# dense12: last five layer-1 batches kept in SBUF for layer 2, with load/store renumbering and the layer-2 high-part copy shared between ScalarE and VectorE

A Trainium2 kernel in raw Bass, reviewed for correctness before it was run.

## The reference

~~~python
import numpy as np
import jax
import jax.numpy as jnp
def _softmax(x, axis=-1):
    return jax.nn.softmax(x, axis=axis)
def _gelu(x):
    return jax.nn.gelu(x, approximate=True)
def _silu(x):
    return jax.nn.silu(x)
def _sigmoid(x):
    return jax.nn.sigmoid(x)
def _layernorm(x, axis=-1, eps=1e-05):
    m = jnp.mean(x, axis=axis, keepdims=True)
    v = jnp.var(x, axis=axis, keepdims=True)
    return (x - m) / jnp.sqrt(v + eps)
def _scatter_add(tgt, idx, src, axis=0):
    return tgt.at[idx].add(src)
def _segment_sum(src, seg, n):
    return jax.ops.segment_sum(src, seg, n)
kernel_name = 'mk_gnn_resnorm_d2_gnn_r64_f189a7'
def setup_inputs(seed: int=0):
    np.random.seed(seed)
    _w = jnp.asarray
    def _rec_inputs():
        import jax
        import jax.numpy as jnp
        _gk = jax.random.key(seed)
        x = -0.0003713 + 1 * jax.random.normal(jax.random.fold_in(_gk, 1), (50000, 256), jnp.float32)
        src = jax.random.randint(jax.random.fold_in(_gk, 2), (12500,), 0, 50000, jnp.int32)
        dst = jax.random.randint(jax.random.fold_in(_gk, 3), (12500,), 0, 50000, jnp.int32)
        _o = jnp.argsort(dst, stable=True)
        src = src[_o]
        dst = dst[_o]
        edge_attr_256 = 0.000133148 + 1.00009 * jax.random.normal(jax.random.fold_in(_gk, 12), (12500, 256), jnp.float32)
        edge_attr_256_n2 = 0.000133148 + 1.00009 * jax.random.normal(jax.random.fold_in(_gk, 13), (12500, 256), jnp.float32)
        edge_type_2 = jax.random.randint(jax.random.fold_in(_gk, 15), (12500,), 0, 2, jnp.int32)
        return (x, src, dst, edge_attr_256, edge_attr_256_n2, edge_type_2)
    x, src, dst, edge_attr_256, edge_attr_256_n2, edge_type_2 = _rec_inputs()
    def _L0_gnn_setup():
        import jax, jax.numpy as jnp
        import numpy as np
        N, E, H = (50000, 6250, 256)
        EPS = 1e-05
        def _bn(h, g, b):
            mean = h.mean(0)
            var = h.var(0)
            return (h - mean) * jax.lax.rsqrt(var + EPS) * g + b
        key = jax.random.key(seed)
        ks = jax.random.split(key, 12)
        s = 1.0 / np.sqrt(H)
        return {'x': jax.random.normal(ks[0], (N, H), jnp.float32), 'edge_index': jax.random.randint(ks[1], (2, E), 0, N, jnp.int32), 'edge_attr': jax.random.normal(ks[2], (E, H), jnp.float32), 'bases': jax.random.normal(ks[3], (E, H), jnp.float32), 'W_pre': jax.random.normal(ks[4], (H, H), jnp.float32) * s, 'b_pre': jnp.zeros((H,), jnp.float32), 'W1': jax.random.normal(ks[5], (H, H), jnp.float32) * s, 'b1': jnp.zeros((H,), jnp.float32), 'g1': jnp.ones((H,), jnp.float32), 'be1': jnp.zeros((H,), jnp.float32), 'W2': jax.random.normal(ks[6], (H, H), jnp.float32) * s, 'b2': jnp.zeros((H,), jnp.float32), 'g2': jnp.ones((H,), jnp.float32), 'be2': jnp.zeros((H,), jnp.float32)}
    _L0_gnn_all = _L0_gnn_setup()
    _L0_gnn_in = {k: v for k, v in _L0_gnn_all.items() if k in ('W_pre', 'b_pre', 'W1', 'b1', 'g1', 'be1', 'W2', 'b2', 'g2', 'be2')}
    del _L0_gnn_all
    def _L1_gnn_setup():
        import jax, jax.numpy as jnp
        import numpy as np
        N_NODES = 10000
        N_EDGES = 5000
        D = 256
        D_OUT = 256
        NUM_REL = 2
        key = jax.random.key(seed)
        ks = jax.random.split(key, 16)
        s = 1.0 / np.sqrt(D)
        inp = {}
        inp['feat'] = jax.random.normal(ks[0], (N_NODES, D), dtype=jnp.float32)
        inp['src'] = jax.random.randint(ks[1], (N_EDGES,), 0, N_NODES, dtype=jnp.int32)
        inp['dst'] = jax.random.randint(ks[2], (N_EDGES,), 0, N_NODES, dtype=jnp.int32)
        inp['rel'] = jax.random.randint(ks[3], (N_EDGES,), 0, NUM_REL, dtype=jnp.int32)
        inp['W_rel'] = jax.random.normal(ks[4], (NUM_REL, D, D), dtype=jnp.float32) * s
        inp['b_rel'] = jax.random.normal(ks[5], (NUM_REL, D), dtype=jnp.float32) * s
        inp['W_ih'] = jax.random.normal(ks[6], (4 * D, D), dtype=jnp.float32) * s
        inp['b_ih'] = jax.random.normal(ks[7], (4 * D,), dtype=jnp.float32) * s
        inp['b_hh'] = jax.random.normal(ks[8], (4 * D,), dtype=jnp.float32) * s
        h = D // 2
        inp['W1'] = jax.random.normal(ks[9], (h, D), dtype=jnp.float32) * s
        inp['b1'] = jax.random.normal(ks[10], (h,), dtype=jnp.float32) * s
        inp['W2'] = jax.random.normal(ks[11], (h, h), dtype=jnp.float32) * (1.0 / np.sqrt(h))
        inp['b2'] = jax.random.normal(ks[12], (h,), dtype=jnp.float32) * (1.0 / np.sqrt(h))
        inp['W3'] = jax.random.normal(ks[13], (D_OUT, h), dtype=jnp.float32) * (1.0 / np.sqrt(h))
        inp['b3'] = jax.random.normal(ks[14], (D_OUT,), dtype=jnp.float32) * (1.0 / np.sqrt(h))
        return inp
    _L1_gnn_all = _L1_gnn_setup()
    _L1_gnn_in = {k: v for k, v in _L1_gnn_all.items() if k in ('W_rel', 'b_rel', 'W_ih', 'b_ih', 'b_hh', 'W1', 'b1', 'W2', 'b2', 'W3', 'b3')}
    del _L1_gnn_all
    return {'x': x, 'src': src, 'dst': dst, 'edge_attr_256': edge_attr_256, 'edge_attr_256_n2': edge_attr_256_n2, 'edge_type_2': edge_type_2, 'L0_gnn_W_pre': _L0_gnn_in['W_pre'], 'L0_gnn_b_pre': _L0_gnn_in['b_pre'], 'L0_gnn_W1': _L0_gnn_in['W1'], 'L0_gnn_b1': _L0_gnn_in['b1'], 'L0_gnn_g1': _L0_gnn_in['g1'], 'L0_gnn_be1': _L0_gnn_in['be1'], 'L0_gnn_W2': _L0_gnn_in['W2'], 'L0_gnn_b2': _L0_gnn_in['b2'], 'L0_gnn_g2': _L0_gnn_in['g2'], 'L0_gnn_be2': _L0_gnn_in['be2'], 'L1_gnn_W_rel': _L1_gnn_in['W_rel'], 'L1_gnn_b_rel': _L1_gnn_in['b_rel'], 'L1_gnn_W_ih': _L1_gnn_in['W_ih'], 'L1_gnn_b_ih': _L1_gnn_in['b_ih'], 'L1_gnn_b_hh': _L1_gnn_in['b_hh'], 'L1_gnn_W1': _L1_gnn_in['W1'], 'L1_gnn_b1': _L1_gnn_in['b1'], 'L1_gnn_W2': _L1_gnn_in['W2'], 'L1_gnn_b2': _L1_gnn_in['b2'], 'L1_gnn_W3': _L1_gnn_in['W3'], 'L1_gnn_b3': _L1_gnn_in['b3']}
def reference(x, src, dst, edge_attr_256, edge_attr_256_n2, edge_type_2, L0_gnn_W_pre, L0_gnn_b_pre, L0_gnn_W1, L0_gnn_b1, L0_gnn_g1, L0_gnn_be1, L0_gnn_W2, L0_gnn_b2, L0_gnn_g2, L0_gnn_be2, L1_gnn_W_rel, L1_gnn_b_rel, L1_gnn_W_ih, L1_gnn_b_ih, L1_gnn_b_hh, L1_gnn_W1, L1_gnn_b1, L1_gnn_W2, L1_gnn_b2, L1_gnn_W3, L1_gnn_b3):
    import jax
    import jax.numpy as jnp
    def _L0_gnn_ref(x, edge_index, edge_attr, bases, W_pre, b_pre, W1, b1, g1, be1, W2, b2, g2, be2):
        import jax, jax.numpy as jnp
        import numpy as np
        N, E, H = (50000, 6250, 256)
        EPS = 1e-05
        def _bn(h, g, b):
            mean = h.mean(0)
            var = h.var(0)
            return (h - mean) * jax.lax.rsqrt(var + EPS) * g + b
        src_idx, dst_idx = (edge_index[0], edge_index[1])
        edge_feat = jax.nn.gelu((x[src_idx] + edge_attr) @ W_pre + b_pre, approximate=False) * bases
        aggr = jax.ops.segment_sum(edge_feat, dst_idx, num_segments=N)
        y = x + aggr
        h = jnp.maximum(_bn(y @ W1 + b1, g1, be1), 0.0)
        h = jnp.maximum(_bn(h @ W2 + b2, g2, be2), 0.0)
        return y + h
    def _L1_gnn_ref(feat, src, dst, rel, W_rel, b_rel, W_ih, b_ih, b_hh, W1, b1, W2, b2, W3, b3):
        import jax, jax.numpy as jnp
        import numpy as np
        N_NODES = 10000
        N_EDGES = 5000
        D = 256
        D_OUT = 256
        NUM_REL = 2
        n_nodes = feat.shape[0]
        S = feat[src]
        def edge_nn(x, W, b):
            h = jax.nn.relu(x @ W.T + b)
            return jax.nn.relu(h @ W.T + b)
        msgs = jnp.zeros_like(S)
        for r in range(W_rel.shape[0]):
            msgs = jnp.where((rel == r)[:, None], edge_nn(S, W_rel[r], b_rel[r]), msgs)
        agg = jax.ops.segment_sum(msgs, dst, num_segments=n_nodes)
        gates = agg @ W_ih.T + b_ih + b_hh
        i, f, g, o = jnp.split(gates, 4, axis=-1)
        c = jax.nn.sigmoid(i) * jnp.tanh(g)
        hn = jax.nn.sigmoid(o) * jnp.tanh(c)
        x = jax.nn.relu(hn @ W1.T + b1)
        x = jax.nn.relu(x @ W2.T + b2)
        return x @ W3.T + b3
    edge_index = jnp.stack([src, dst])
    x = _layernorm(x + _L0_gnn_ref(x, edge_index, edge_attr_256, edge_attr_256_n2, L0_gnn_W_pre, L0_gnn_b_pre, L0_gnn_W1, L0_gnn_b1, L0_gnn_g1, L0_gnn_be1, L0_gnn_W2, L0_gnn_b2, L0_gnn_g2, L0_gnn_be2), axis=-1)
    x = _layernorm(x + _L1_gnn_ref(x, src, dst, edge_type_2, L1_gnn_W_rel, L1_gnn_b_rel, L1_gnn_W_ih, L1_gnn_b_ih, L1_gnn_b_hh, L1_gnn_W1, L1_gnn_b1, L1_gnn_W2, L1_gnn_b2, L1_gnn_W3, L1_gnn_b3), axis=-1)
    return x
_drawn_inputs = setup_inputs
def setup_inputs(seed=0):
    import zlib
    import numpy as np
    out = dict(_drawn_inputs(seed))
    spreads = {'L0_gnn_b_pre': (0.0, 0.423),
     'L0_gnn_b1': (0.0, 0.8),
     'L0_gnn_g1': (1.0, 0.2),
     'L0_gnn_be1': (0.0, 0.317),
     'L0_gnn_b2': (0.0, 0.8),
     'L0_gnn_g2': (1.0, 0.2),
     'L0_gnn_be2': (0.0, 0.1)}
    factors = {'L1_gnn_W_rel': 3.206,
     'L1_gnn_b_rel': 8.0,
     'L1_gnn_W_ih': 2.732,
     'L1_gnn_b_ih': 8.0,
     'L1_gnn_b_hh': 8.0,
     'L1_gnn_W1': 2.715}
    for name, (base, spread) in spreads.items():
        noise = np.random.default_rng([zlib.crc32(name.encode()), seed]).standard_normal(out[name].shape)
        drawn = base * np.exp(spread * noise) if base else spread * noise
        out[name] = jnp.asarray(drawn.astype(out[name].dtype))
    for name, factor in factors.items():
        out[name] = (out[name] * factor).astype(out[name].dtype)
    return out
~~~

## The kernel before

This version passed the check below.

Parts that the change does not touch are left out, as marked.

~~~python
from contextlib import ExitStack, contextmanager
import numpy as np
import concourse.bass as bass
from concourse import mybir
F32 = mybir.dt.float32
F32R = mybir.dt.float32r
I32 = mybir.dt.int32
U8 = mybir.dt.uint8
ALU = mybir.AluOpType
ACT = mybir.ActivationFunctionType
P = 128
F = 256
C = F // P
J = 4
B = J * P
EPS = 1e-5
NO_NODE = -5.0
REL, IH, M1, M2, M3, NBLK = 0, 8, 20, 22, 23, 25
GATES = 3
GATE_ROWS = (0, 2, 3)
COLS = 40
class Shapes:
# ... lines 23 to 69 left out
def edges0(nc, A, K, S):
    with ExitStack() as c:
        used = c.enter_context(stage_semaphores(nc))
        def sb(name, shape, dt=F32):
            return c.enter_context(nc.sbuf_tensor(name, shape, dt))
        def sem(name):
            used.append(nc.alloc_semaphore(name))
# ... lines 77 to 110 left out
        pT = [c.enter_context(nc.psum_tensor(f"pT{n}", [P, C, B], F32)) for n in range(2)]
        pU = c.enter_context(nc.psum_tensor("pU", [P, C, B], F32))
        pS = c.enter_context(nc.psum_tensor("pS", [P, J, F], F32))
# ... lines 114 to 132 left out
        EB = S.EB
        @block.sync
        def _(sp):
# ... lines 136 to 173 left out
            sp.wait_ge(need_done, 1)
            sp.dma_start(A["need"].rearrange("(n o) -> n o", o=1), need[:]).then_inc(need_kept, 16)
            sp.dma_start(A["passed"].rearrange("(n o) -> n o", o=1), passed[:]).then_inc(need_kept, 16)
            sp.wait_ge(need_kept, 32)
            sp.dma_start(K.need[:], A["need"].rearrange("(o n) -> o n", o=1)).then_inc(need_kept, 16)
            sp.dma_start(K.passed[:], A["passed"].rearrange("(o n) -> o n", o=1)).then_inc(need_kept, 16)
            sp.wait_ge(need_kept, 64)
# ... lines 181 to 184 left out
            sp.wait_ge(lo_done, EB - 1)
            sp.dma_start(rows, A["rows"]).then_inc(wm_full, 16)
        @block.gpsimd
        def _(pool):
            bound = pool.to_reg(S.N - 1)
            def gather(k):
                if k >= 3:
                    pool.wait_ge(turned, k - 2)
                for j in range(J):
                    t = k * J + j
# ... lines 195 to 213 left out
        def _(pe):
            def turn(k):
# ... lines 216 to 218 left out
                for cc in range(C):
                    for j in range(J):
                        last = pe.transpose(pT[k % 2][:, cc, j * P:(j + 1) * P], edge[:, k % 3, j, cc * P:(cc + 1) * P],
                                            K.ident[:])
                last.then_inc(turned, 1)
            def dense(k):
                pe.wait_ge(lo_done, k + 1)
# ... lines 226 to 233 left out
            def back(k):
                pe.wait_ge(scanned, k + 1)
                if k >= 1:
                    pe.wait_ge(kept, k)
                for j in range(J):
                    for cc in range(C):
# ... lines 240 to 261 left out
            for ic in range(C):
                last = mm3(pe, pU[:, 0, 0:P], (wm_h[:, ic], wm_l[:, ic]), (hid_h[:, ic], hid_l[:, ic]), ic == 0, ic == C - 1)
            last.then_inc(product, 1)
            pe.wait_ge(mlp_done, 2)
            mm3(pe, pU[:, 0, 0:P], (wm_h[:, M2 - M1], wm_l[:, M2 - M1]), (a1h, a1l), True, True).then_inc(product, 1)
            pe.wait_ge(mlp_done, 3)
            w3_h, w3_l = (w[:, M3 - M1:M3 - M1 + C].rearrange("p b o -> p (b o)") for w in (wm_h, wm_l))
            mm3(pe, pU[:, 0, 0:F], (a1h, a1l), (w3_h, w3_l), True, True).then_inc(product, 1)
        @block.scalar
        def _(act):
            def copy(n):
                at = slice(n * S.piece, (n + 1) * S.piece if n < EB - 1 else S.N)
                act.dma_start(A["y"][at, :], A["x"][at, :]).then_inc(K.copied, 16)
            def hi(k):
                act.wait_ge(added, k + 1)
                if k >= 1:
                    act.wait_ge(u_done, k)
                act.activation(e_h[:], attr[:, k % 4], ACT.Copy).then_inc(hi_done, 1)
            def gelu(k):
                act.wait_ge(u_done, k + 1)
# ... lines 282 to 288 left out
            def keep(k):
                act.wait_ge(backed, k + 1)
                act.activation(K.sums[:, k * J:(k + 1) * J], pS[:], ACT.Copy).then_inc(kept, 1)
            copy(0)
            copy(1)
# ... lines 294 to 308 left out
            act.activation(cell_t[:], cell[:], ACT.Tanh).then_inc(gates_on, 1)
            act.wait_ge(product, 1)
            act.activation(a1[:], pU[:, 0, 0:P], ACT.Relu, bias=K.m_b[:, 0:1]).then_inc(relu_done, 1)
            act.wait_ge(product, 2)
            act.activation(a1[:], pU[:, 0, 0:P], ACT.Relu, bias=K.m_b[:, 1:2]).then_inc(relu_done, 1)
        @block.vector
        def _(dve):
# ... lines 316 to 322 left out
            def add(k):
                dve.wait_ge(turned, k + 1)
                dve.wait_ge(attr_full[k % 4], 16 * (k // 4 + 1))
                dve.tensor_tensor(out=attr[:, k % 4], in0=pT[k % 2][:], in1=attr[:, k % 4], op=ALU.add).then_inc(added, 1)
            def lo(k):
                dve.wait_ge(hi_done, k + 1)
                dve.tensor_tensor(out=e_l[:], in0=attr[:, k % 4], in1=e_h[:].bitcast(F32),
                                  op=ALU.subtract).then_inc(lo_done, 1)
# ... lines 331 to 334 left out
            def sums(k):
                dve.wait_ge(msg_done, k + 1)
                if k == 0:
                    dve.wait_ge(cont_full, 16)
                else:
                    dve.wait_ge(scanned, k)
                for cc in range(C):
                    start = msg[:, (k - 1) % 3, cc, B - 1:B] if k else 0.0
                    last = dve.tensor_tensor_scan(msg[:, k % 3, cc], cont[:, k * B:(k + 1) * B], msg[:, k % 3, cc], start,
                                                  ALU.mult, ALU.add)
# ... lines 345 to 368 left out
            then(dve.tensor_tensor(out=pick[:], in0=pick[:], in1=differs[:], op=ALU.mult))
            dve.tensor_tensor(out=K.target[:], in0=pick[:], in1=slot_f[:], op=ALU.add)
            then(dve.tensor_copy(end[:], end_i[:]))
            then(dve.tensor_scalar(out=starts_in[:], in0=first_i[:], scalar1=end[:, 0:1], scalar2=None, op0=ALU.is_lt))
            then(dve.tensor_reduce(out=count[:], in_=starts_in[:], axis=mybir.AxisListType.X, op=ALU.add))
            then(dve.tensor_scalar(out=need[:], in0=count[:], scalar1=1.0, scalar2=None, op0=ALU.max))
            then(dve.tensor_scalar(out=begin[:], in0=begin_i[:], scalar1=float(S.last_node), scalar2=None, op0=ALU.min))
            then(dve.tensor_copy(last_dst[:], last_i[:]))
# ... lines 377 to 393 left out
            dve.memset(K.ones[:].bitcast(F32), 1.0)
            then(dve.memset(K.rows[:].bitcast(F32), 0.0))
            then(dve.tensor_scalar(out=keep_l[:], in0=K.part[0:4], scalar1=2.0, scalar2=None, op0=ALU.is_ge))
            then(dve.tensor_scalar(out=keep_h[:], in0=K.part[0:4], scalar1=2.0, scalar2=None, op0=ALU.is_lt))
# ... lines 398 to 401 left out
            for r, mark in ((0, even), (1, odd)):
                then(dve.scalar_tensor_tensor(out=rows[:, 0], in0=pU[0:4, 1, r * F:(r + 1) * F], scalar=mark[:, 0:1],
                                              in1=rows[:, 0], op0=ALU.mult, op1=ALU.add))
            then(dve.tensor_copy(rows_h.bitcast(F32R), rows))
            then(dve.tensor_tensor(out=rows_l, in0=rows, in1=rows_h, op=ALU.subtract))
            then(dve.tensor_scalar(out=rows_l, in0=rows_l, scalar1=keep_l[:, 0:1], scalar2=None, op0=ALU.mult))
            for n in range(2):
                then(dve.scalar_tensor_tensor(out=K.rows[0:4, n], in0=rows_h[:, n], scalar=keep_h[:, 0:1],
                                              in1=rows_l[:, n], op0=ALU.mult, op1=ALU.add))
            dve.wait_ge(gates_on, 3)
# ... lines 412 to 418 left out
            for n in range(2):
                dve.wait_ge(relu_done, n + 1)
                then(dve.tensor_copy(a1h, a1[:]))
                dve.tensor_tensor(out=a1l, in0=a1[:], in1=a1h.bitcast(F32), op=ALU.subtract).then_inc(mlp_done, 1)
            dve.wait_ge(product, 3)
            then(dve.tensor_tensor(out=K.base[:], in0=pU[:, 0, 0:F], in1=K.b3[:], op=ALU.add))
def node_rows(t, S):
    full = t[0:(S.NB - 1) * B, :].rearrange("(n p j) f -> n p (j f)", p=P, j=J)
    def at(k):
        if isinstance(k, int) and k == S.NB - 1:
            return t[S.last_node:S.N, :].rearrange("(p j) f -> p (j f)", j=J)
        return full[bass.ds(k, 1)].rearrange("o p f -> (o p) f")
    return at
def bn_stats_of(dve, out, psum, tail, S):
    if tail:
        psum = psum.rearrange("p (j q) -> p j q", j=J)[:, :, S.dup:P]
    return dve.bn_stats(out, psum)
def bn_coefficients(sem, sb, K, which, stats, coef, name):
    mv, var, rstd, tmp = (sb(f"{name}_mv", [P, C, 2]), sb(f"{name}_var", [P, C]), sb(f"{name}_rstd", [P, C]),
                          sb(f"{name}_tmp", [P, 2, C]))
    step, var_ready, rstd_ready, ready = (sem(f"{name}_step"), sem(f"{name}_var_ready"), sem(f"{name}_rstd_ready"),
                                          sem(f"{name}_ready"))
    b, g, be = (K.bn[:, 3 * which + n] for n in range(3))
    def on_vector(dve):
        for cc in range(C):
            last = dve.bn_aggr(mv[:, cc], stats[:, cc].rearrange("p n s -> p (n s)"))
        last.then_inc(step, 1)
        dve.wait_ge(step, 1)
        dve.tensor_scalar(out=var[:], in0=mv[:, :, 1], scalar1=EPS, scalar2=None, op0=ALU.add).then_inc(var_ready, 1)
        dve.tensor_tensor(out=tmp[:, 0], in0=mv[:, :, 0], in1=b, op=ALU.add).then_inc(step, 1)
        dve.wait_ge(step, 2)
        dve.tensor_tensor(out=tmp[:, 1], in0=b, in1=tmp[:, 0], op=ALU.subtract)
        dve.wait_ge(rstd_ready, 1)
        dve.tensor_tensor(out=coef[:, 0], in0=g, in1=rstd[:], op=ALU.mult).then_inc(step, 1)
        dve.wait_ge(step, 3)
        dve.tensor_tensor(out=tmp[:, 0], in0=tmp[:, 1], in1=coef[:, 0], op=ALU.mult).then_inc(step, 1)
        dve.wait_ge(step, 4)
        dve.tensor_tensor(out=coef[:, 1], in0=tmp[:, 0], in1=be, op=ALU.add).then_inc(ready, 1)
    def on_pool(pool):
        pool.wait_ge(var_ready, 1)
        pool.tensor_tensor(out=rstd[:], in0=var[:], in1=K.minus_half[:, 0:C], op=ALU.pow).then_inc(rstd_ready, 1)
    return ready, on_vector, on_pool
def dense12(nc, A, K, S):
    with ExitStack() as c:
        used = c.enter_context(stage_semaphores(nc))
        def sb(name, shape, dt=F32):
            return c.enter_context(nc.sbuf_tensor("d_" + name, shape, dt))
        def sem(name):
            used.append(nc.alloc_semaphore("d_" + name))
            return used[-1]
        NB, ET = S.NB, S.ET
        early = ET * 3 // 4
        ring = sb("ring", [P, 4, J * F])
        part_h, part_l = sb("part_h", [P, 2, C, B], F32R), sb("part_l", [P, 2, C, B], F32R)
        r = sb("r", [P, 2, C, B])
        h = sb("h", [P, 4, C * B])
        pT = [c.enter_context(nc.psum_tensor(f"d_pT{n}", [P, C, B], F32)) for n in range(2)]
        pH = [c.enter_context(nc.psum_tensor(f"d_pH{n}", [P, C, B], F32)) for n in range(2)]
        added, halved_in = [sem(f"added{n}") for n in range(4)], [sem(f"halved_in{n}") for n in range(4)]
        landed, halved, row_read = sem("landed"), sem("halved"), sem("row_read")
        full, stored = [sem(f"full{n}") for n in range(4)], [sem(f"stored{n}") for n in range(4)]
        turned, relu_done, hi_done, lo_done, product, stats_done, h_done = (
            sem("turned"), sem("relu"), sem("hi"), sem("lo"), sem("product"), sem("stats"), sem("h_done"))
        coef = sb("coef", [P, 2, C])
        coef_ready, coef_vector, coef_pool = bn_coefficients(sem, sb, K, 0, K.stats, coef, "bn1")
        _, coef2_vector, coef2_pool = bn_coefficients(sem, sb, K, 1, K.stats2, K.coef2, "bn2")
        block = c.enter_context(nc.Block())
        def layer2(g):
            return g >= NB
        @block.sync
        def _(sp):
            rows = node_rows(A["y"], S)
            def load(g):
                if 4 <= g < NB + 4:
                    sp.wait_ge(turned, g - 3)
                elif g >= NB + 4:
                    sp.wait_ge(relu_done, g - NB - 3)
                if layer2(g):
                    k = g - NB
                    sp.wait_ge(stored[k % 4], 16 * (k // 4 + 1))
                    source = A["h1"][k]
                else:
                    needed = sp.value_load(K.need[0:1, g:g + 1], min_val=1, max_val=ET)
                    sp.wait_ge(landed, needed)
                    source = rows(g)
                sp.dma_start(ring[:, g % 4], source).then_inc(full[g % 4], 16)
            def store(g):
                sp.wait_ge(h_done, g + 1)
                out = A["h2"][g - NB] if layer2(g) else A["h1"][g]
                sp.dma_start(out, h[:, g % 4]).then_inc(stored[g % 4], 16)
            for g in range(4):
                load(g)
            for g in range(2 * NB + 3):
                if g + 4 < 2 * NB:
                    load(g + 4)
                if g >= 3:
                    store(g - 3)
            for q in range(4):
                sp.wait_ge(stored[q], 16 * ((2 * NB - 1 - q) // 4 + 1))
        @block.gpsimd
        def _(pool):
            bound = pool.to_reg(S.N - 1)
            def scatter(t, done):
                pool.indirect_dma_start(
                    out=A["y"], out_offset=bass.IndirectOffsetOnAxis(ap=K.target[:, t:t + 1], axis=0),
                    in_=K.sums[:, t], in_offset=None, compute_op=ALU.add,
                    bounds_check=bound, oob_is_err=False).then_inc(done[t % 4], 16)
            def take_back(t):
                pool.wait_ge(halved, t // J + 1)
                passed = pool.value_load(K.passed[0:1, t:t + 1], min_val=1, max_val=NB)
                pool.wait_ge(turned, passed)
                pool.sem_inc(row_read, 1)
                if t >= 4:
                    pool.wait_ge(halved_in[t % 4], 16 * (t // 4))
                scatter(t, halved_in)
            pool.wait_ge(K.copied, 16 * S.EB)
            for t in range(ET + 4):
                if t >= 4:
                    pool.wait_ge(added[t % 4], 16 * (t // 4))
                    pool.sem_inc(landed, 1)
                if t < ET:
                    scatter(t, added)
            for t in range(early):
                take_back(t)
            coef_pool(pool)
            for t in range(early, ET):
                take_back(t)
            coef2_pool(pool)
            for q in range(4):
                pool.wait_ge(halved_in[q], 16 * ((ET - 1 - q) // 4 + 1))
        @block.tensor
        def _(pe):
            def turn(g):
                pe.wait_ge(full[g % 4], 16 * (g // 4 + 1))
                if g >= 2:
                    pe.wait_ge(lo_done, g - 1)
                for cc in range(C):
                    for j in range(J):
                        at = j * F + cc * P
                        last = pe.transpose(pT[g % 2][:, cc, j * P:(j + 1) * P], ring[:, g % 4, at:at + P], K.ident[:])
                last.then_inc(turned, 1)
            def multiply(g):
                w = 2 if layer2(g) else 1
                pe.wait_ge(lo_done, g + 1)
                if g >= 2:
                    pe.wait_ge(h_done, g - 1)
                for oc in range(C):
                    for ic in range(C):
                        cols = slice(oc * P, (oc + 1) * P)
                        last = mm3(pe, pH[g % 2][:, oc], (K.w0_h[:, w, ic, cols], K.w0_l[:, w, ic, cols]),
                                   (part_h[:, g % 2, ic], part_l[:, g % 2, ic]), ic == 0, ic == C - 1)
                last.then_inc(product, 1)
            turn(0)
            for g in range(2 * NB):
                if not layer2(g + 1):
                    turn(g + 1)
                multiply(g)
        @block.scalar
        def _(act):
            def hi(g):
                act.wait_ge(turned, g + 1)
                if g >= 2:
                    act.wait_ge(product, g - 1)
                act.activation(part_h[:, g % 2], pT[g % 2][:], ACT.Copy).then_inc(hi_done, 1)
            def relu(g):
                k = g - NB
                act.wait_ge(full[g % 4], 16 * (g // 4 + 1))
                if k >= 2:
                    act.wait_ge(lo_done, g - 1)
                for cc in range(C):
                    last = act.activation(r[:, g % 2, cc], ring[:, g % 4, cc * B:(cc + 1) * B], ACT.Relu,
                                          bias=coef[:, 1, cc:cc + 1], scale=coef[:, 0, cc:cc + 1])
                last.then_inc(relu_done, 1)
            def out(g):
                act.wait_ge(stats_done, g + 1)
                if g >= 4:
                    act.wait_ge(stored[g % 4], 16 * (g // 4))
                act.activation(h[:, g % 4].rearrange("p (c n) -> p c n", c=C), pH[g % 2][:], ACT.Copy).then_inc(h_done, 1)
            def halve(n):
                act.wait_ge(landed, min((n + 1) * J, ET))
                piece = K.sums[:, n * J:(n + 1) * J]
                act.activation(piece, piece, ACT.Copy, scale=-0.5).then_inc(halved, 1)
            hi(0)
            hi(1)
            for g in range(1, NB + 1):
                if g + 1 < NB:
                    hi(g + 1)
                out(g - 1)
                if g >= 8 and g % 3 == 2 and (g - 8) // 3 < S.EB:
                    halve((g - 8) // 3)
            act.wait_ge(coef_ready, 1)
            for g in range(NB, NB + 3):
                relu(g)
            for g in range(NB + 1, 2 * NB + 1):
                if g + 2 < 2 * NB:
                    relu(g + 2)
                out(g - 1)
        @block.vector
        def _(dve):
            def lo(g):
                dve.wait_ge(hi_done, g + 1)
                dve.tensor_tensor(out=part_l[:, g % 2], in0=pT[g % 2][:], in1=part_h[:, g % 2].bitcast(F32),
                                  op=ALU.subtract).then_inc(lo_done, 1)
            def parts(g):
                dve.wait_ge(relu_done, g - NB + 1)
                dve.wait_ge(product, g - 1)
                dve.tensor_copy(part_h[:, g % 2], r[:, g % 2]).then_inc(hi_done, 1)
                dve.wait_ge(hi_done, g + 1)
                dve.tensor_tensor(out=part_l[:, g % 2], in0=r[:, g % 2], in1=part_h[:, g % 2].bitcast(F32),
                                  op=ALU.subtract).then_inc(lo_done, 1)
            def stats(g):
                k, kept = (g - NB, K.stats2) if layer2(g) else (g, K.stats)
                dve.wait_ge(product, g + 1)
                for cc in range(C):
                    last = bn_stats_of(dve, kept[:, cc, k], pH[g % 2][:, cc], k == NB - 1, S)
                last.then_inc(stats_done, 1)
            lo(0)
            lo(1)
            for g in range(1, NB + 1):
                stats(g - 1)
                if g + 1 < NB:
                    lo(g + 1)
            dve.wait_ge(stats_done, NB)
            coef_vector(dve)
            parts(NB)
            parts(NB + 1)
            for g in range(NB + 1, 2 * NB + 1):
                stats(g - 1)
                if g + 1 < 2 * NB:
                    parts(g + 1)
            dve.wait_ge(stats_done, 2 * NB)
            coef2_vector(dve)
def row_stats(dve, stats, rows, done):
    for j in range(J):
        last = dve.bn_stats(stats[:, j], rows[:, j])
    last.then_inc(done, 1)
def row_moments(dve, mv, stats, past, done):
    dve.sem_inc(past, 1)
    for j in range(J):
        last = dve.bn_aggr(mv[:, j], stats[:, j])
    last.then_inc(done, 1)
def dense3(nc, A, K, S):
    with ExitStack() as c:
        used = c.enter_context(stage_semaphores(nc))
        def sb(name, shape, dt=F32):
            return c.enter_context(nc.sbuf_tensor(name, shape, dt))
        def sem(name):
            used.append(nc.alloc_semaphore(name))
            return used[-1]
        h2 = sb("d3_h2", [P, 4, C * B])
        y = sb("d3_y", [P, 4, J * F])
        r = sb("d3_r", [P, 2, C, B])
        s = sb("d3_s", [P, 4, J, F])
        x1 = sb("d3_x1", [P, 4, J, F])
        u = sb("d3_u", [P, 4, J, F])
        o = sb("d3_o", [P, 4, J, F])
        raw_wl = sb("d3_raw_wl", [P, NBLK, P])
# ... lines 676 to 678 left out
        pN = [c.enter_context(nc.psum_tensor(f"d3_pN{n}", [P, J, F], F32)) for n in range(2)]
        h2_full, y_full = [sem(f"d3_h2_full{n}") for n in range(4)], [sem(f"d3_y_full{n}") for n in range(4)]
        x1_out, o_out = ([sem(f"d3_x1_out{n}") for n in range(4)],
                               [sem(f"d3_o_out{n}") for n in range(4)])
        relu_done, turned, s_done, st1_done, st2_done, x1_done, x1_rest, u_done, o_done = (
            sem("d3_relu"), sem("d3_turned"), sem("d3_s_done"), sem("d3_st1_done"), sem("d3_st2_done"),
            sem("d3_x1_done"), sem("d3_x1_rest"), sem("d3_u_done"), sem("d3_o_done"))
# ... lines 686 to 691 left out
        def both(k):
            return slice(0 if real(k + 3) else J, 2 * J if real(k) else J)
        @block.sync
        def _(sp):
            rows = node_rows(A["y"], S)
            x1_rows, out_rows = node_rows(A["x1"], S), node_rows(A["out"], S)
            def load_h2(k, q):
                sp.dma_start(h2[:, q], A["h2"][bass.ds(k, 1)].rearrange("o p f -> (o p) f")).then_inc(h2_full[q], 16)
            def load_y(k, q):
                sp.dma_start(y[:, q], rows(k)).then_inc(y_full[q], 16)
            def at(k):
                return k if isinstance(k, int) else sp.snap(k)
            def fresh(k):
                return slice(S.dup, P) if isinstance(k, int) and k == S.NB - 1 else slice(0, P)
            for q in range(4):
                load_h2(q, q)
                load_y(q, q)
            def step(k, q):
                h2_next, y_next, x1_now, o_now = at(k + 8), at(k + 7), at(k + 1), at(k - 1)
                if real(k + 8) and real(k + 4):
                    sp.wait_ge(relu_done, k + 5)
                    load_h2(h2_next, q)
                if real(k + 7) and real(k + 3):
                    sp.wait_ge(s_done, k + 4)
                    load_y(y_next, (q + 3) % 4)
# ... lines 717 to 730 left out
        def _(pe):
            def turn(k, b):
                pe.wait_ge(relu_done, k + 1)
                wait(pe, s_done, k - 1)
                for j in range(J):
                    for cc in range(C):
                        last = pe.transpose(pN[b][:, j, cc * P:(cc + 1) * P], r[:, b, cc, j * P:(j + 1) * P], K.ident[:])
                last.then_inc(turned, 1)
            turn(0, 0)
            turn(1, 1)
# ... lines 741 to 744 left out
        def _(act):
            def relu(k, q):
                act.wait_ge(h2_full[q], 4 * (k - q) + 16)
                wait(act, turned, k - 1)
                for cc in range(C):
                    last = act.activation(r[:, q % 2, cc], h2[:, q, cc * B:(cc + 1) * B], ACT.Relu,
                                          bias=K.coef2[:, 1, cc:cc + 1], scale=K.coef2[:, 0, cc:cc + 1])
                last.then_inc(relu_done, 1)
            def normed(k, q):
                act.wait_ge(nb_done, k + 4)
# ... lines 755 to 759 left out
            def x1_part(k, q):
                act.wait_ge(nb_done, k + 1)
                wait(act, x1_out[q], 4 * (k - q))
                before = (q - 3) % 4
                for j in range(on_vector, J):
                    last = act.activation(x1[:, q, j], s[:, q, j], ACT.Identity, bias=nb[:, before, j:j + 1],
                                          scale=rs[:, before, j:j + 1])
                last.then_inc(x1_rest, 1)
            def step(k, q):
# ... lines 769 to 777 left out
        def _(pool):
# ... lines 779 to 794 left out
            def step(k, q):
                if real(k + 1):
                    add_base(k + 1, (q + 1) % 4)
                if real(k + 3) or real(k):
                    deviations(k, q)
            batch_steps(pool, S.NB, step, 4)
        @block.vector
        def _(dve):
            def add(k, q):
                dve.wait_ge(turned, k + 1)
                dve.wait_ge(y_full[q], 4 * (k - q) + 16)
                wait(dve, x1_done, k - 3)
# ... lines 807 to 809 left out
            def normed(k, q):
                dve.wait_ge(rs_done, k + 1)
                wait(dve, x1_out[q], 4 * (k - q))
                before = (q - 3) % 4
                for j in range(on_vector):
                    last = dve.tensor_scalar(out=x1[:, q, j], in0=s[:, q, j], scalar1=mv[:, before, j, 0:1],
                                             scalar2=rs[:, before, j:j + 1], op0=ALU.subtract, op1=ALU.mult)
                last.then_inc(x1_done, 1)
            def step(k, q):
# ... lines 819 to 842 left out
def edges1(nc, A, K, S):
    with ExitStack() as c:
        used = c.enter_context(stage_semaphores(nc))
        def sb(name, shape, dt=F32):
            return c.enter_context(nc.sbuf_tensor(name, shape, dt))
        def sem(name):
            used.append(nc.alloc_semaphore("e1_" + name))
# ... lines 850 to 852 left out
        EB = S.EB
# ... lines 854 to 870 left out
        pX = c.enter_context(nc.psum_tensor("pX", [P, C, B], F32))
        pR = c.enter_context(nc.psum_tensor("pR", [P, C, B], F32))
        pG = c.enter_context(nc.psum_tensor("pG", [P, C, B], F32))
        pM = c.enter_context(nc.psum_tensor("pM", [P, C * B], F32))
# ... lines 875 to 917 left out
        def _(pool):
            last_node = pool.to_reg(S.N - 1)
            def fetch_src(k):
                if k >= 2:
                    pool.wait_ge(turned, k - 1)
                for j in range(tiles(k)):
                    t = k * J + j
# ... lines 925 to 937 left out
            def deviations(k):
# ... lines 939 to 945 left out
                pool.tensor_tensor(out=nb[:, some], in0=nm[:, some], in1=rs[:, some], op=ALU.mult).then_inc(nb_done, 1)
            def store(k):
                pool.wait_ge(o_done, k + 1)
                for j in range(tiles(k)):
# ... lines 950 to 969 left out
        def _(pe):
            def turn(k):
# ... lines 972 to 974 left out
                for cc in range(C):
                    for j in range(tiles(k)):
                        last = pe.transpose(pX[:, cc, j * P:(j + 1) * P], xs[:, k % 2, j, cc * P:(cc + 1) * P], K.ident[:])
                last.then_inc(turned, 1)
            def relation(k, r):
                pe.wait_ge(xt_lo, k + 1)
# ... lines 981 to 1060 left out
        def _(act):
            def turned_hi(k):
                act.wait_ge(turned, k + 1)
                if k >= 1:
                    act.wait_ge(rel_done, C * 2 * k)
                act.activation(xt[0][:, :, wide(k)], pX[:, :, wide(k)], ACT.Copy).then_inc(xt_hi, 1)
            def relation_hi(k, r):
                act.wait_ge(hid_done, C * (2 * k + r + 1))
                if k >= 1:
                    act.wait_ge(m_done, C * k)
                act.activation(hidp[r][0][:, :, wide(k)], hid[r][:, :, wide(k)], ACT.Copy).then_inc(hid_hi, 1)
            def message(k):
                for cc in range(C):
                    act.wait_ge(m_done, C * k + cc + 1)
                    if k >= 2:
                        act.wait_ge(agg_lo, C * (k - 2) + cc + 1)
                        act.wait_ge(summed, C * (k - 1) + cc + 1)
                    act.activation(msg[:, k % 2, cc, wide(k)], pL[:, cc, wide(k)], ACT.Relu).then_inc(msg_done, 1)
            def sum_hi(k):
                if k >= 1:
                    act.wait_ge(gate_done, C * GATES * k)
                for cc in range(C):
                    act.wait_ge(summed, C * k + cc + 1)
                    act.activation(aggp[0][:, cc, wide(k)], msg[:, k % 2, cc, wide(k)], ACT.Copy).then_inc(agg_hi, 1)
            def gates(k, g, func):
                if k >= 1:
                    act.wait_ge(hn_done if g == 2 else cell_done, k)
                for cc in range(C):
                    act.wait_ge(gate_done, C * (GATES * k + g) + cc + 1)
                    act.activation(gate[g][:, cc, wide(k)], pG[:, cc, wide(k)], func,
                                   bias=K.gate_b[:, g * C + cc:g * C + cc + 1]).then_inc(gate_on, 1)
            def first_mlp(k):
                act.wait_ge(m1_done, k + 1)
                if k >= 1:
                    act.wait_ge(m2_done, k)
                act.activation(m1p[0][:, wide(k)], pG[:, 0, wide(k)], ACT.Relu, bias=K.m_b[:, 0:1]).then_inc(m1_hi, 1)
                if k >= 1:
                    act.wait_ge(m1_lo, k)
                act.activation(m1[:, wide(k)], pG[:, 0, wide(k)], ACT.Relu, bias=K.m_b[:, 0:1]).then_inc(m1_on, 1)
            def second_mlp(k):
                act.wait_ge(m2_done, k + 1)
                if k >= 1:
                    act.wait_ge(y_done, k)
                act.activation(m2p[0][:, wide(k)], pG[:, 1, wide(k)], ACT.Relu, bias=K.m_b[:, 1:2]).then_inc(m2_hi, 1)
                if k >= 1:
                    act.wait_ge(m2_lo, k)
                act.activation(m2[:, wide(k)], pG[:, 1, wide(k)], ACT.Relu, bias=K.m_b[:, 1:2]).then_inc(m2_on, 1)
            def normed(k):
                act.wait_ge(nb_done, k + 1)
# ... lines 1110 to 1114 left out
            for k in range(-2, EB + 1):
# ... lines 1116 to 1127 left out
                if real(k):
# ... lines 1129 to 1134 left out
                    if k >= 1:
                        act.wait_ge(m1_done, k)
                    act.activation(hnp[0][:, :, wide(k)], hn[:, :, wide(k)], ACT.Copy).then_inc(hn_hi, 1)
                if real(k - 1):
                    normed(k - 1)
# ... lines 1140 to 1144 left out
        def _(dve):
            def low(parts, whole, k, hi_done, lo_done, count):
                at = (..., wide(k))
                dve.wait_ge(hi_done, count)
                dve.tensor_tensor(out=parts[1][at], in0=whole[at], in1=parts[0][at].bitcast(F32),
                                  op=ALU.subtract).then_inc(lo_done, 1)
# ... lines 1151 to 1172 left out
            for k in range(-2, EB + 1):
# ... lines 1174 to 1195 left out
                if real(k - 1):
# ... lines 1197 to 1200 left out
                    rows = slice(0, tiles(k - 1))
                    dve.tensor_tensor(out=u[:, rows], in0=pY[:, rows], in1=xd[:, (k - 1) % 2, rows], op=ALU.add).then_inc(u_done, 1)
                    dve.wait_ge(u_done, k)
                    for j in range(tiles(k - 1)):
# ... lines 1205 to 1227 left out
class Persistent:
    def __init__(self, nc, c, S):
        def sb(name, shape, dt=F32):
            return c.enter_context(nc.sbuf_tensor("k_" + name, shape, dt))
# ... lines 1232 to 1248 left out
        self.copied = c.enter_context(nc.semaphore("copied"))
        self.wl_full = c.enter_context(nc.semaphore("wl_full"))
def build(nc, A, nodes, edges):
    S = Shapes(nodes, edges)
    for name, shape in (("y", (S.N, F)), ("x1", (S.N, F)),
                        ("h1", (S.NB, P, C * B)), ("h2", (S.NB, P, C * B))):
        A[name] = nc.dram_tensor(f"scratch_{name}", shape, F32, kind="Internal").ap()
    A["cont"] = nc.dram_tensor("scratch_cont", (S.TC * P,), U8, kind="Internal").ap()
    A["has"] = nc.dram_tensor("scratch_has", (2, S.TC * P), F32, kind="Internal").ap()
    A["has_u8"] = nc.dram_tensor("scratch_has_u8", (2, S.TC * P), U8, kind="Internal").ap()
    A["need"] = nc.dram_tensor("scratch_need", (S.NB,), I32, kind="Internal").ap()
    A["passed"] = nc.dram_tensor("scratch_passed", (S.ET,), I32, kind="Internal").ap()
    with ExitStack() as c:
        def sb(name, shape, dt=F32):
            return nc.sbuf_tensor("k_" + name, shape, dt)
        K = Persistent(nc, c, S)
# ... lines 1265 to 1273 left out
def laid_out(i):
    E = i["src"].shape[0]
    S = Shapes(i["x"].shape[0], E)
    def edges_to(v, fill):
        out = np.full((S.TC * P,) + v.shape[1:], fill, v.dtype)
        out[0:E] = v
        return out
    def turned(v):
        return edges_to(v, 0).reshape(S.EB, B, C, P).transpose(0, 3, 2, 1)
    dst = edges_to(i["dst"], -1)
# ... lines 1284 to 1311 left out
def kernel(**inputs):
# ... lines 1313 to 1316 left out
    for name, value in laid_out({n: np.asarray(v) for n, v in inputs.items()}).items():
        a = np.ascontiguousarray(value)
        arrays[f"in_{name}"] = a
        A[name] = nc.dram_tensor(f"in_{name}", a.shape, mybir.dt.from_np(a.dtype), kind="ExternalInput").ap()
    nodes, edges = inputs["x"].shape[0], inputs["src"].shape[0]
    A["out"] = nc.dram_tensor("out_0", (nodes, F), F32, kind="ExternalOutput").ap()
# ... lines 1323 to 1325 left out
~~~

## The change

The last five layer-1 results stay in an SBUF buffer `held`, and layer 2 starts with those batches, so they skip the store to `h1` and the load back. Loads and stores are renumbered through `loads`, `stores`, `load_no` and `store_no`, so that the four-slot rings and their semaphores keep exact counts. In layer 2 every third batch has its float32r high part made on ScalarE straight after the relu, which takes a copy off VectorE. Batch-norm statistics and `h2` rows are still indexed by batch number, so the new order does not alter the result.

~~~diff
--- before.py
+++ after.py
@@ -467,12 +467,18 @@
             used.append(nc.alloc_semaphore("d_" + name))
             return used[-1]
         NB, ET = S.NB, S.ET
         early = ET * 3 // 4
+        HELD = 5
+        passes = [(1, k) for k in range(NB)] + [(2, (NB - HELD + n) % NB) for n in range(NB)]
+        loads = [g for g, (layer, k) in enumerate(passes) if layer == 1 or k < NB - HELD]
+        stores = [g for g, (layer, k) in enumerate(passes) if layer == 2 or k < NB - HELD]
+        load_no, store_no = {g: n for n, g in enumerate(loads)}, {g: n for n, g in enumerate(stores)}
         ring = sb("ring", [P, 4, J * F])
         part_h, part_l = sb("part_h", [P, 2, C, B], F32R), sb("part_l", [P, 2, C, B], F32R)
         r = sb("r", [P, 2, C, B])
         h = sb("h", [P, 4, C * B])
+        held = sb("held", [P, HELD, C * B])
         pT = [c.enter_context(nc.psum_tensor(f"d_pT{n}", [P, C, B], F32)) for n in range(2)]
         pH = [c.enter_context(nc.psum_tensor(f"d_pH{n}", [P, C, B], F32)) for n in range(2)]
         added, halved_in = [sem(f"added{n}") for n in range(4)], [sem(f"halved_in{n}") for n in range(4)]
         landed, halved, row_read = sem("landed"), sem("halved"), sem("row_read")
@@ -484,38 +490,50 @@
         _, coef2_vector, coef2_pool = bn_coefficients(sem, sb, K, 1, K.stats2, K.coef2, "bn2")
         block = c.enter_context(nc.Block())
         def layer2(g):
             return g >= NB
+        def hi_on_scalar(g):
+            return g % 3 == 0
+        def source(g):
+            k = passes[g][1]
+            return held[:, k - (NB - HELD)] if k >= NB - HELD else ring[:, load_no[g] % 4]
+        def target(g):
+            layer, k = passes[g]
+            return held[:, k - (NB - HELD)] if g not in store_no else h[:, store_no[g] % 4]
         @block.sync
         def _(sp):
             rows = node_rows(A["y"], S)
-            def load(g):
-                if 4 <= g < NB + 4:
-                    sp.wait_ge(turned, g - 3)
-                elif g >= NB + 4:
-                    sp.wait_ge(relu_done, g - NB - 3)
-                if layer2(g):
-                    k = g - NB
+            def load(n):
+                g = loads[n]
+                layer, k = passes[g]
+                if n >= 4:
+                    before = loads[n - 4]
+                    if layer2(before):
+                        sp.wait_ge(relu_done, before - NB + 1)
+                    else:
+                        sp.wait_ge(turned, before + 1)
+                if layer == 2:
                     sp.wait_ge(stored[k % 4], 16 * (k // 4 + 1))
-                    source = A["h1"][k]
+                    got = A["h1"][k]
                 else:
-                    needed = sp.value_load(K.need[0:1, g:g + 1], min_val=1, max_val=ET)
+                    needed = sp.value_load(K.need[0:1, k:k + 1], min_val=1, max_val=ET)
                     sp.wait_ge(landed, needed)
-                    source = rows(g)
-                sp.dma_start(ring[:, g % 4], source).then_inc(full[g % 4], 16)
-            def store(g):
+                    got = rows(k)
+                sp.dma_start(ring[:, n % 4], got).then_inc(full[n % 4], 16)
+            def store(n):
+                g = stores[n]
+                layer, k = passes[g]
                 sp.wait_ge(h_done, g + 1)
-                out = A["h2"][g - NB] if layer2(g) else A["h1"][g]
-                sp.dma_start(out, h[:, g % 4]).then_inc(stored[g % 4], 16)
-            for g in range(4):
-                load(g)
+                sp.dma_start(A["h2" if layer == 2 else "h1"][k], h[:, n % 4]).then_inc(stored[n % 4], 16)
+            for n in range(4):
+                load(n)
             for g in range(2 * NB + 3):
-                if g + 4 < 2 * NB:
-                    load(g + 4)
-                if g >= 3:
-                    store(g - 3)
+                if g in load_no and load_no[g] + 4 < len(loads):
+                    load(load_no[g] + 4)
+                if g - 3 in store_no:
+                    store(store_no[g - 3])
             for q in range(4):
-                sp.wait_ge(stored[q], 16 * ((2 * NB - 1 - q) // 4 + 1))
+                sp.wait_ge(stored[q], 16 * ((len(stores) - 1 - q) // 4 + 1))
         @block.gpsimd
         def _(pool):
             bound = pool.to_reg(S.N - 1)
             def scatter(t, done):
@@ -580,21 +598,25 @@
                 if g >= 2:
                     act.wait_ge(product, g - 1)
                 act.activation(part_h[:, g % 2], pT[g % 2][:], ACT.Copy).then_inc(hi_done, 1)
             def relu(g):
-                k = g - NB
-                act.wait_ge(full[g % 4], 16 * (g // 4 + 1))
-                if k >= 2:
+                if g in load_no:
+                    act.wait_ge(full[load_no[g] % 4], 16 * (load_no[g] // 4 + 1))
+                if g >= NB + 2:
                     act.wait_ge(lo_done, g - 1)
                 for cc in range(C):
-                    last = act.activation(r[:, g % 2, cc], ring[:, g % 4, cc * B:(cc + 1) * B], ACT.Relu,
+                    last = act.activation(r[:, g % 2, cc], source(g)[:, cc * B:(cc + 1) * B], ACT.Relu,
                                           bias=coef[:, 1, cc:cc + 1], scale=coef[:, 0, cc:cc + 1])
                 last.then_inc(relu_done, 1)
+                if hi_on_scalar(g):
+                    act.wait_ge(product, g - 1)
+                    act.wait_ge(relu_done, g - NB + 1)
+                    act.activation(part_h[:, g % 2], r[:, g % 2], ACT.Copy).then_inc(hi_done, 1)
             def out(g):
                 act.wait_ge(stats_done, g + 1)
-                if g >= 4:
-                    act.wait_ge(stored[g % 4], 16 * (g // 4))
-                act.activation(h[:, g % 4].rearrange("p (c n) -> p c n", c=C), pH[g % 2][:], ACT.Copy).then_inc(h_done, 1)
+                if g in store_no and store_no[g] >= 4:
+                    act.wait_ge(stored[store_no[g] % 4], 16 * (store_no[g] // 4))
+                act.activation(target(g).rearrange("p (c n) -> p c n", c=C), pH[g % 2][:], ACT.Copy).then_inc(h_done, 1)
             def halve(n):
                 act.wait_ge(landed, min((n + 1) * J, ET))
                 piece = K.sums[:, n * J:(n + 1) * J]
                 act.activation(piece, piece, ACT.Copy, scale=-0.5).then_inc(halved, 1)
@@ -619,16 +641,18 @@
                 dve.wait_ge(hi_done, g + 1)
                 dve.tensor_tensor(out=part_l[:, g % 2], in0=pT[g % 2][:], in1=part_h[:, g % 2].bitcast(F32),
                                   op=ALU.subtract).then_inc(lo_done, 1)
             def parts(g):
-                dve.wait_ge(relu_done, g - NB + 1)
-                dve.wait_ge(product, g - 1)
-                dve.tensor_copy(part_h[:, g % 2], r[:, g % 2]).then_inc(hi_done, 1)
+                if not hi_on_scalar(g):
+                    dve.wait_ge(relu_done, g - NB + 1)
+                    dve.wait_ge(product, g - 1)
+                    dve.wait_ge(hi_done, g)
+                    dve.tensor_copy(part_h[:, g % 2], r[:, g % 2]).then_inc(hi_done, 1)
                 dve.wait_ge(hi_done, g + 1)
                 dve.tensor_tensor(out=part_l[:, g % 2], in0=r[:, g % 2], in1=part_h[:, g % 2].bitcast(F32),
                                   op=ALU.subtract).then_inc(lo_done, 1)
             def stats(g):
-                k, kept = (g - NB, K.stats2) if layer2(g) else (g, K.stats)
+                k, kept = passes[g][1], K.stats2 if layer2(g) else K.stats
                 dve.wait_ge(product, g + 1)
                 for cc in range(C):
                     last = bn_stats_of(dve, kept[:, cc, k], pH[g % 2][:, cc], k == NB - 1, S)
                 last.then_inc(stats_done, 1)
~~~

## The check

The check is the build for the chip, then a run in the instruction-level simulator with its race detector on. The run must end, and the outputs must be finite and agree with the reference within bounds. The ways it can end:

A. it passes
B. a data race: two accesses to the same memory (SBUF, PSUM or DRAM) that nothing orders, a PSUM bank conflict among them
C. a semaphore race: a wait that different increments can meet, or an increment or clear that is not ordered with a wait and can change what the wait sees
D. deadlock or hang: instructions wait on each other for ever, whether the build finds the cycle, the simulator stops, or the run times out
E. NaN or inf turns up in an output or on the way
F. wrong values: finite, but they differ from the reference by more than the check allows
G. a read of memory that was never written or still holds another tile's data, or an access out of bounds
H. the build refuses the kernel: no space, an operand or instruction that the hardware rules do not allow, or a check of the builder such as low-precision accumulation
I. the chip stops the program with an error

## The review, before the run

The numbers used are B = 512, N = 50000, NB = 98 and HELD = 5. Layer 2 then runs k = 93..97 and afterwards 0..92. `load_no[g]` is g for g < 98 and g-5 from g = 103. `store_no[g]` is g for g < 93 and g-5 from g = 98. Both lists hold 191 entries.

**Ring slots: safe.** `load(98)` (g = 103, slot 2) waits `turned` >= 95, which covers the transposes of batch 94 in slot 2. `load(102)` waits `relu_done` >= 6, which is relu(103). The reader of load 98 waits `full[2]` >= 400, and slot 2 has had exactly 25 loads by then.

**Store slots: safe.** out(98) is store 93 and waits `stored[1]` >= 368, met by store 89. The closing waits use `len(stores)`. A layer-2 load of k < 93 waits for store number k, whose count is unchanged. `h1` rows 93..97 are neither written nor read.

**held: safe.** ScalarE both writes and reads it. Before relu(98), out(97) waited on stats(97), which follows multiply(97), which waited `h_done` >= 96, so held[0..2] are complete. relu(100) waits `lo_done` >= 99. That is parts(98), which waited for relu(98), an instruction after out(97) in ScalarE's order. This covers held[3] and held[4].

**Deadlock: none found.** The new ScalarE wait in relu(g+2) needs multiply(g). That needs out(g-2) and parts(g), and neither lies behind the waiting instruction. SyncE issues each load well before the relu that needs it.

**Overwrites of r, part_h, part_l and pH: safe.** relu(g) waits `lo_done` >= g-1. Both makers of `part_h` wait `product` >= g-1. On scalar batches, stats(g-2) has already waited `product` >= g-1 before `part_l` is rewritten.

**Statistics and tail: safe.** `k` comes from `passes`, so the tail slice still goes with k = 97. Numerics are unchanged in kind, because the scalar copy to float32r is the one layer 1 already uses.

**SBUF space.** `held` adds 20 KiB per partition to about 56 KiB of stage buffers plus `K.sums`. The rest of the persistent set is not visible, so a small build risk remains.

**hi_done: least trusted.** In layer 2 this one counter is raised by two engines. VectorE raises it from `dve.tensor_copy(part_h...)` when g % 3 != 0. ScalarE raises it inside `relu(g)` when g % 3 == 0.

Take a scalar batch g. Before its copy, ScalarE waits `lo_done` >= g-1 (parts(g-2)), `product` >= g-1 (multiply(g-2)) and its own `relu_done`. None of these depends on VectorE's copy for g-1. multiply(g-2) needs only parts(g-2) and out(g-4).

VectorE in parts(g-1) issues its copy and then executes `dve.wait_ge(hi_done, g+1)`, which there means hi_done >= g. The counter stands at g-1 beforehand. Either VectorE's copy for g-1 or ScalarE's copy for g can raise it to g.

The first case is g = 99. parts(98) waits for 99 from a base of 98. ScalarE's hi(99) needs only `product` >= 98 and `relu_done` >= 2. The same pair recurs at 101/102, 104/105 and so on.

If ScalarE's increment comes first, the subtract is released while `part_h[:, (g-1) % 2]` is still being written by the preceding VectorE copy. The Trainium skill (VectorE: DVE Perf Modes) says a same-engine read after write is not made safe by the drain and needs a semaphore.

The added `dve.wait_ge(hi_done, g)` does not help. parts(g-1) has already waited for that value, and it guards only scalar-then-vector order. The missing guard is a ScalarE wait for hi_done >= g before its copy.

In likely timing VectorE's copy lands first, because ScalarE must still run relu(99). Values would then be right, but nothing enforces that order. A detector that works from ordering should report the ambiguous wait, as a semaphore race before a data race.

Chances: A 0.19, B 0.10, C 0.61, D 0.03, E 0.01, F 0.02, G 0.01, H 0.03, I 0.00.

Forecast: C

## The result

The version failed with a semaphore race.

~~~text
SemaphoreRace: Activation (I-9768) increments semaphore 123:d_hi from 99 to 100 and is not ordered after DVE (I-11051)'s wait for it >= 99, which can be met by DVE (I-11049) (incremented it to 99) and also by this update: on hardware the wait may pass after either.
~~~

## The repair

A later version passed the same check. Against the failing version:

~~~diff
--- before.py
+++ after.py
@@ -479,18 +479,19 @@
         h = sb("h", [P, 4, C * B])
         held = sb("held", [P, HELD, C * B])
         pT = [c.enter_context(nc.psum_tensor(f"d_pT{n}", [P, C, B], F32)) for n in range(2)]
         pH = [c.enter_context(nc.psum_tensor(f"d_pH{n}", [P, C, B], F32)) for n in range(2)]
         added, halved_in = [sem(f"added{n}") for n in range(4)], [sem(f"halved_in{n}") for n in range(4)]
         landed, halved, row_read = sem("landed"), sem("halved"), sem("row_read")
         full, stored = [sem(f"full{n}") for n in range(4)], [sem(f"stored{n}") for n in range(4)]
         turned, relu_done, hi_done, lo_done, product, stats_done, h_done = (
             sem("turned"), sem("relu"), sem("hi"), sem("lo"), sem("product"), sem("stats"), sem("h_done"))
+        hi2_scalar, hi2_vector = sem("hi2_scalar"), sem("hi2_vector")
         coef = sb("coef", [P, 2, C])
         coef_ready, coef_vector, coef_pool = bn_coefficients(sem, sb, K, 0, K.stats, coef, "bn1")
         _, coef2_vector, coef2_pool = bn_coefficients(sem, sb, K, 1, K.stats2, K.coef2, "bn2")
         block = c.enter_context(nc.Block())
         def layer2(g):
             return g >= NB
         def hi_on_scalar(g):
             return g % 3 == 0
         def source(g):
@@ -604,19 +605,19 @@
                 if g >= NB + 2:
                     act.wait_ge(lo_done, g - 1)
                 for cc in range(C):
                     last = act.activation(r[:, g % 2, cc], source(g)[:, cc * B:(cc + 1) * B], ACT.Relu,
                                           bias=coef[:, 1, cc:cc + 1], scale=coef[:, 0, cc:cc + 1])
                 last.then_inc(relu_done, 1)
                 if hi_on_scalar(g):
                     act.wait_ge(product, g - 1)
                     act.wait_ge(relu_done, g - NB + 1)
-                    act.activation(part_h[:, g % 2], r[:, g % 2], ACT.Copy).then_inc(hi_done, 1)
+                    act.activation(part_h[:, g % 2], r[:, g % 2], ACT.Copy).then_inc(hi2_scalar, 1)
             def out(g):
                 act.wait_ge(stats_done, g + 1)
                 if g in store_no and store_no[g] >= 4:
                     act.wait_ge(stored[store_no[g] % 4], 16 * (store_no[g] // 4))
                 act.activation(target(g).rearrange("p (c n) -> p c n", c=C), pH[g % 2][:], ACT.Copy).then_inc(h_done, 1)
             def halve(n):
                 act.wait_ge(landed, min((n + 1) * J, ET))
                 piece = K.sums[:, n * J:(n + 1) * J]
                 act.activation(piece, piece, ACT.Copy, scale=-0.5).then_inc(halved, 1)
@@ -636,24 +637,26 @@
                     relu(g + 2)
                 out(g - 1)
         @block.vector
         def _(dve):
             def lo(g):
                 dve.wait_ge(hi_done, g + 1)
                 dve.tensor_tensor(out=part_l[:, g % 2], in0=pT[g % 2][:], in1=part_h[:, g % 2].bitcast(F32),
                                   op=ALU.subtract).then_inc(lo_done, 1)
             def parts(g):
-                if not hi_on_scalar(g):
+                on_scalar = sum(hi_on_scalar(n) for n in range(NB, g + 1))
+                if hi_on_scalar(g):
+                    dve.wait_ge(hi2_scalar, on_scalar)
+                else:
                     dve.wait_ge(relu_done, g - NB + 1)
                     dve.wait_ge(product, g - 1)
-                    dve.wait_ge(hi_done, g)
-                    dve.tensor_copy(part_h[:, g % 2], r[:, g % 2]).then_inc(hi_done, 1)
-                dve.wait_ge(hi_done, g + 1)
+                    dve.tensor_copy(part_h[:, g % 2], r[:, g % 2]).then_inc(hi2_vector, 1)
+                    dve.wait_ge(hi2_vector, g + 1 - NB - on_scalar)
                 dve.tensor_tensor(out=part_l[:, g % 2], in0=r[:, g % 2], in1=part_h[:, g % 2].bitcast(F32),
                                   op=ALU.subtract).then_inc(lo_done, 1)
             def stats(g):
                 k, kept = passes[g][1], K.stats2 if layer2(g) else K.stats
                 dve.wait_ge(product, g + 1)
                 for cc in range(C):
                     last = bn_stats_of(dve, kept[:, cc, k], pH[g % 2][:, cc], k == NB - 1, S)
                 last.then_inc(stats_done, 1)
             lo(0)
~~~

## Which parts matter

Each of these was run through the same check:

- only the part of the repair at lines 488 to 488 (from `coef = sb("coef", [P, 2, C])`) of the failing version: failed with a semaphore race, as before
- the repair without its part at lines 613 to 613 (from `act.activation(part_h[:, g % 2], r[:, g % 2], ACT.Copy).then_inc(hi_do`) of the failing version: deadlocked ("DeadlockException: Deadlock detected! / simulate(): machine quiescent with 11 timeline(s) still parked — deadlock: /   core 0 I-11052: parked on SemWait { wait: SyncWait { sync_type: semaphore, id: 128, ant_name: Some("d_hi2_scalar"), wait_mode: sem_ge_imm, wait_value: Some(1), wait_reg: None }, receive_overhead_ns: 7 }")
- the repair without its part at lines 645 to 650 (from `if not hi_on_scalar(g):`) of the failing version: deadlocked ("DeadlockException: Deadlock detected! / simulate(): machine quiescent with 11 timeline(s) still parked — deadlock: /   core 0 I-11053: parked on SemWait { wait: SyncWait { sync_type: semaphore, id: 123, ant_name: Some("d_hi"), wait_mode: sem_ge_imm, wait_value: Some(100), wait_reg: None }, receive_overhead_ns: 7 }")

## Why

In the failing version `hi_done` is raised by two engines inside layer 2. `parts(g)` on VectorE raises it with `dve.tensor_copy(part_h[:, g % 2], r[:, g % 2]).then_inc(hi_done, 1)` when g % 3 is not 0. `relu(g)` on ScalarE raises it with `act.activation(part_h[:, g % 2], r[:, g % 2], ACT.Copy).then_inc(hi_done, 1)` when g % 3 is 0. The counter has one number line, and each wait means "the copy of my own batch is done" only if the increments arrive in batch order.

With 50000 nodes and 512 rows per batch, NB is 98. Layer 1 leaves `hi_done` at 98, and lo(97) has waited for that. The first layer-2 batch is g = 98, and 98 % 3 is 2, so VectorE makes the copy. It raises the counter to 99 and then executes `dve.wait_ge(hi_done, g + 1)`, which is a wait for 99.

The next batch, g = 99, belongs to ScalarE. Before its copy ScalarE waits for `product` >= 98, which is multiply(97) of layer 1, and for `relu_done` >= 2, its own count. The wait on `lo_done` applies only from `g >= NB + 2`. So nothing orders this copy after parts(98), and its increment can also be the one that brings the counter to 99.

The message states this pair. VectorE "incremented it to 99", Activation went "from 99 to 100", and the wait for 99 could be met by either. By the same lines the pair recurs wherever a vector batch comes just before a scalar one, for example at 101/102.

The version before the change also raised `hi_done` from two engines, but in separate phases: ScalarE in layer 1 and VectorE in layer 2, with lo(97) waiting for the last ScalarE increment in between. The added `dve.wait_ge(hi_done, g)` gives no protection. The preceding `parts` or `lo` call has already waited for that value, and ScalarE is not held by it.

The repair gives each layer-2 producer its own semaphore. ScalarE raises `hi2_scalar`, VectorE raises `hi2_vector`, and `parts` waits on the one that belongs to the batch. The targets count correctly: parts(98) waits for `hi2_vector` >= 1, parts(99) for `hi2_scalar` >= 1, and parts(100) for `hi2_vector` >= 100 + 1 - 98 - 1 = 2. No foreign increment can meet any of these waits, so the ambiguity is removed and not merely hidden.

The part runs show that the edits stand together. Allocating the semaphores alone fails as before. Without the edit in `relu`, parts(99) waits for `d_hi2_scalar` to reach 1 and nothing raises it. Without the edit in `parts`, ScalarE no longer raises `d_hi` in layer 2, so the counter stays at 99 after parts(98) while parts(99), the first call to ask for 100, waits for ever. In the first, no instruction sends the awaited signal. In the second, the only further increments of `d_hi` are VectorE's own, behind the stuck wait.

Removing `dve.wait_ge(hi_done, g)` belongs to the same edit. The wait was inert in the failing version, but with the repair nothing in layer 2 raises `hi_done`, which stays at 98, so by the code a kept wait would hang at parts(100). `held`, `passes`, and the load and store numbering are untouched by the repair and pass with it.

One smaller repair is conceivable: `act.wait_ge(hi_done, g)` before ScalarE's copy (not run). It would force batch order among the increments. Whether the checker accepts it is not settled, since its message asks for the increment to be ordered after the wait. The evidence also does not show whether any output would have been wrong.

## On a chip

It could do harm on a chip: if ScalarE's increment came first, VectorE's subtract would start with no semaphore behind its own copy into `part_h`. The Trainium skill's page "VectorE: DVE Perf Modes" reports such same-engine reads after writes returning stale data, which here would put wrong low parts into the product. In the simulated run VectorE's increment came first for this pair, and how often the other order would occur on a chip was not run.

## The review in hindsight

The review was right, and it named the engines, the semaphore and the first pair of batches. The deciding step was to list the waits in front of ScalarE's copy and find that "None of these depends on VectorE's copy for g-1". It then put numbers on it: "parts(98) waits for 99 from a base of 98", which is the wait and the count in the tool's message.

It also tested the added `dve.wait_ge(hi_done, g)` instead of accepting it as the guard, and saw that the value had already been waited for.

One sentence goes further than the evidence: "The missing guard is a ScalarE wait for hi_done >= g before its copy." That would order one increment after the other. The message speaks of an increment not ordered after the wait, and the repair that passed split the counter instead. Whether the suggested guard passes the check was not run.

## What to carry to other kernels

When work that raises one counter is divided between two engines, list for each increment which waits it could satisfy, and check that something holds the later increment back until the earlier one has happened. An extra wait on one engine does not by itself order the other engine's increment. One semaphore per producer, with each wait counting only that producer's increments, removed the ambiguity here. Move the increments and the waits together, since changing only one side left a wait that nothing could meet.
